# A change to a kernel

A Trainium2 kernel in raw Bass. Each change is traced through the code before it is run; then its result is given, and at the end why.

## The inputs

The reference program's inputs, by name, type and shape:

~~~text
L0_attn_x: float32 [8, 512, 256]
L0_attn_ln_gamma: float32 [256]
L0_attn_ln_beta: float32 [256]
L0_attn_W_in: float32 [1024, 256]
L0_attn_conv_w: float32 [512, 1, 4]
L0_attn_conv_b: float32 [512]
L0_attn_W_out: float32 [256, 512]
L0_attn_A: float32 [16, 16]
L0_attn_Bm: float32 [16, 512]
L0_attn_Cm: float32 [16, 512]
L0_ffn_w1: float32 [8, 256, 1024]
L0_ffn_b1: float32 [8, 1024]
L0_ffn_w2: float32 [8, 1024, 256]
L0_ffn_b2: float32 [8, 256]
L0_ffn_wr: float32 [256, 8]
L0_ffn_br: float32 [8]
L0_c: float32 [8, 256]
L0_wmod: float32 [256, 1536]
~~~

## The kernel

This version passes the check below. Parts that the changes do not touch are left out, as marked.

~~~python
from contextlib import ExitStack
import concourse.bass as bass
from concourse import mybir
F32 = mybir.dt.float32
F32R = mybir.dt.float32r
BF16 = mybir.dt.bfloat16
I32 = mybir.dt.int32
ALU = mybir.AluOpType
ACT = mybir.ActivationFunctionType
AX = mybir.AxisListType
P = 128
EPS = 1e-5
class Step:
    TURN = 1
    def __init__(self, turns, plus):
        self.turns, self.plus = turns, plus
        self.place = plus % self.TURN
        self.turn = turns + plus // self.TURN if plus >= self.TURN else turns
        self.n = turns * self.TURN + plus
    def __add__(self, k):
        return type(self)(self.turns, self.plus + k)
class Batch(Step):
    TURN = 2
class Tile(Step):
    TURN = 4
def bcast(ap, axis, n):
    ap = ap.unsqueeze(axis)
    shape = list(ap.shape)
    shape[axis] = n
    return ap.to_broadcast(shape)
def adaln_mamba_moe(nc, x, gamma, beta, W_in, W_inT, conv_w, conv_b, W_outT, A, AT, BmT, Cm,
                    w1, b1, w2, b2, wr, br, cT, wmod, out):
    B, L, D = x.shape
    T = B * L
    DI = W_outT.shape[0]
    NS = A.shape[0]
    E, _, FF = w1.shape
    KD = D // P
    KC = DI // P
    KF = FF // P
    JT = L // P
    NT = T // P
    CH = P // NS
    NC = L // CH
    LEVELS = NC.bit_length() - 1
    TAPS = conv_w.shape[2]
    SLOTS = (T - E) // P + E
    NM = wmod.shape[1] // D
    GB = (NM - 1) * D
    WE = KD * FF
    FAR = 2 * T
    table = nc.dram_tensor("token_rows", [T, 3 * D], F32).ap()
    mod_dram = nc.dram_tensor("mod_rows", [B, NM * D], F32).ap()
    gb_dram = nc.dram_tensor("gb_rows", [B, D], F32).ap()
    bias_dram = nc.dram_tensor("bias_parts", [3, E * (FF + D)], BF16).ap()
    ctx = ExitStack()
    with ctx:
        def sb(name, shape, dt=F32):
            return ctx.enter_context(nc.sbuf_tensor(name, shape, dt))
        def sem(name):
            return ctx.enter_context(nc.semaphore(name))
        raw = sb("raw", [P, 2, WE + KF * D])
        stage = sb("stage", [P, WE + KF * D])
        w_parts = sb("w_parts", [P, 2, 2, WE + KF * D], F32R)
# ... lines 65 to 112 left out
        cm_t = raw[:, 1, 0:DI]
        w_ga = raw[:, 1, DI + 2 * L:DI + 2 * L + KC * D].rearrange("p (k n) -> p k n", k=KC)
        v_sb = raw[0:NS, 1, DI:DI + L]
        spread = raw[:, 1, DI + L:DI + 2 * L]
        wmod_sb = raw[:, 0, 0:KD * NM * D].rearrange("p (k n) -> p k n", k=KD)
        wx_nat = raw[:, 0, KD * NM * D:4096].rearrange("p (k d) -> p k d", k=KC)
        mod_sb = xh[0:B, :, :, :].rearrange("p a j d -> p (a j d)")[:, 0:NM * D]
        sgn = y_sb[0:B, 0, :]
        silc = y_sb[:, 1, 0:2 * KD * B].rearrange("p (s k b) -> p s k b", s=2, k=KD)
        bmT = y_sb[:, 3, 0:KC * NS].rearrange("p (k s) -> p k s", k=KC)
        NB = E * (FF + D) // P
# ... lines 124 to 132 left out
        r_cmp = h2T.rearrange("p k t -> p (k t)")[:, 256:576]
        after_hot = mods[:, 3 * NT * SLOTS:]
        small = after_hot[:, 0:10 * NT].rearrange("p (v t) -> p v t", v=10)
        r_m1, r_mv, r_m2, r_dif, r_gate, r_slot, r_lo, r_hi = (small[:, i, :] for i in range(8))
        r_int = small[:, 8, :].bitcast(I32)
        r_int2 = small[:, 9, :].bitcast(I32)
        r_cnt2 = sb("r_cnt2", [P, 2])
        r_e = sb("r_e", [P, 6, E + 1])
        hot_lo = [y_sb[:, :, :].rearrange("p k t -> p (k t)").rearrange("p (t m) -> p t m", m=P),
                  xh[:, :, :, :].rearrange("p a j d -> p (a j d)").rearrange("p (t m) -> p t m", m=P)]
        hot_hi = mods[:, 0:NT * SLOTS].rearrange("p (t k) -> p t k", t=NT)
        hot_val = mods[:, NT * SLOTS:3 * NT * SLOTS].rearrange("p (t v k) -> p t v k", t=NT, v=2)
        inv = after_hot[:, 320:398].rearrange("p (v k) -> p v k", v=2)
        idx_f = after_hot[:, 398:476].rearrange("p (v k) -> p v k", v=2)
        idx_i = after_hot[:, 476:554].bitcast(I32).rearrange("p (v k) -> p v k", v=2)
        tile_tab = sb("tile_tab", [1, 4, SLOTS], I32)
        EXPERT, PLACE, OTHER, PART = range(4)
        ek_f = sb("ek_f", [1, 2, SLOTS])
        idx_k = sb("idx_k", [P, Tile.TURN, 2], I32)
        bias = proj[0:3, :].bitcast(BF16)
        bias1 = bias[:, 0:E * FF].rearrange("p (e n) -> p e n", e=E)
        bias2 = bias[:, E * FF:E * (FF + D)].rearrange("p (e n) -> p e n", e=E)
        rows = mods[:, 0:Tile.TURN * 3 * D].rearrange("p (b n) -> p b n", b=Tile.TURN)
        hid = xh[:, :, :, :].rearrange("p a j d -> p a (j d)")
        res = rec[:, 0:2, :].rearrange("p a (b d) -> p (a b) d", b=2)
        banks = [ctx.enter_context(nc.psum_tensor(f"bank{i}", [P, 512], F32)) for i in range(8)]
        ROT, ROTN = 2, 4
        OUT0 = 6
        TR = (0, 7)
        rot = [banks[ROT + i][:, :] for i in range(ROTN)]
        state_ps = banks[1]
        ld_w, ld_small, ld_wmod = sem("ld_w"), sem("ld_small"), sem("ld_wmod")
        ld_x = [sem(f"ld_x{i}") for i in range(2)]
        ld_mp = [sem(f"ld_mp{i}") for i in range(2)]
        ld_cm = sem("ld_cm")
        ld_stage, ld_raw, w_hi, w_lo = sem("ld_stage"), sem("ld_raw"), sem("w_hi"), sem("w_lo")
        st_mod, st_bias, st_rec = sem("st_mod"), sem("st_bias"), sem("st_rec")
        ld_bias = sem("ld_bias")
# ... lines 171 to 186 left out
        ro_d, ro_p, ro_a = sem("ro_d"), sem("ro_p"), sem("ro_a")
        idx_done = sem("idx_done")
        got = [sem(f"got{i}") for i in range(Tile.TURN)]
        put = [sem(f"put{i}") for i in range(Tile.TURN)]
        t1_ps, hT_hi, hT_lo = sem("t1_ps"), sem("hT_hi"), sem("hT_lo")
        f1_ps, hid_done = sem("f1_ps"), sem("hid_done")
        t2_ps, hidT_hi, hidT_lo, f2_ps = sem("t2_ps"), sem("hidT_hi"), sem("hidT_lo"), sem("f2_ps")
        gated, res_done = sem("gated"), sem("res_done")
        def batches(eng, step):
            step(Batch(0, 0), first=True, last=False)
            with eng.Fori(0, B // 2 - 1) as r:
                step(Batch(r, 1), first=False, last=False)
                step(Batch(r, 2), first=False, last=False)
            step(Batch(B // 2 - 1, 1), first=False, last=True)
        def tiles(eng, step):
            turns = (SLOTS - 1) // Tile.TURN
            with eng.Fori(0, turns) as r:
                for p in range(1, Tile.TURN + 1):
                    step(Tile(r, 0) + p)
            for k in range(turns * Tile.TURN + 1, SLOTS):
                step(Tile(0, 0) + k)
        def is_last(k):
            return isinstance(k.n, int) and k.n == SLOTS - 1
        FIRST_TILE, LAST_TILE = Tile(0, 0), Tile(0, 0) + (SLOTS - 1)
        def hold(eng, s, value):
            eng.wait_ge(s, value)
            eng.sem_inc(held, 1)
        def load_expert(eng, dst, e, done):
            eng.dma_start(dst[:, 0:WE].rearrange("p (k n) -> p k n", k=KD),
                          w1[e].rearrange("(k p) n -> p k n", p=P)).then_inc(done, 16)
            eng.dma_start(dst[:, WE:].rearrange("p (k n) -> p k n", k=KF),
                          w2[e].rearrange("(k p) n -> p k n", p=P)).then_inc(done, 16)
        def at(ap, i):
            return ap[:, bass.ds(i, 1)].rearrange("p o n -> p (o n)")
        def lookup(eng, what, k):
            return eng.value_load(tile_tab[0:1, what, bass.ds(k.n, 1)], min_val=0, max_val=(E - 1 if what == EXPERT else 1))
        AHEAD = 1
        def start_ahead(eng, *sems):
            for s in sems:
                eng.sem_inc(s, AHEAD)
        MOD_READY = 15
        BIAS_READY = 20
        POWERS_READY = 35
        N_CONST = 24
        NORM = 10
        NORM_H = NORM + 2
        HOT_READY, DIFF_READY, CNTB_READY, LO_READY, INDEX_READY = 5, 8, 11, 33, 47
        SCAN = LEVELS + 4
        block = ctx.enter_context(nc.Block())
        @block.sync
        def _(sp):
            x_v = x.rearrange("b (j p) d -> b p j d", p=P)
            start_ahead(sp, st_rec)
            def load_in(b):
                sp.dma_start(x_sb[:, b.place], x_v[b.n]).then_inc(ld_x[b.place], 16)
            def load_mod_in(b):
                sp.dma_start(mod_in[:, b.place].rearrange("p v d -> p (v d)"),
                             mod_dram[b.n, 0:3 * D].partition_broadcast(P)).then_inc(ld_x[b.place], 16)
            def load_mod_post(b):
                sp.dma_start(mod_post[:, b.place].rearrange("p v d -> p (v d)"),
                             mod_dram[b.n, 3 * D:GB].partition_broadcast(P)).then_inc(ld_mp[b.place], 16)
            def store_rows(b):
                sp.wait_ge(h2_done, 2 * JT * b.n + 2 * JT)
                sp.dma_start(table.rearrange("(b j p) n -> b p j n", p=P, j=JT)[b.n, :, :, 0:2 * D],
                             rec[:, :, :]).then_inc(st_rec, 16)
# ... lines 252 to 277 left out
            for b in (Batch(0, 0), Batch(0, 1)):
                load_mod_in(b)
                load_mod_post(b)
            sp.wait_ge(w_lo, 2)
            load_expert(sp, stage[:, :], 1, ld_stage)
            for b in range(B):
# ... lines 284 to 287 left out
            def step(i, first, last):
                if first:
                    return
                if not last:
                    sp.wait_ge(xh_done, 2 * i.n)
                    sp.wait_ge(w_ga_done, i.n)
                    load_in(i + 1)
                    load_mod_in(i + 1)
                store_rows(i + -1)
                if not last:
                    load_mod_post(i + 1)
# ... lines 299 to 305 left out
            for e in range(3, E):
                sp.wait_ge(ld_raw, 32 * (e - 2))
                if e >= 4:
                    sp.wait_ge(w_lo, 2 * (e - 1))
                load_expert(sp, raw[:, e % 2], e, ld_raw)
        @block.scalar
        def _(act):
# ... lines 313 to 316 left out
            def first_hi(e):
                act.wait_ge(ld_stage, 32 * (e + 1))
                for h in range(2):
                    act.activation(w_parts[:, e, 0, h * WE:(h + 1) * WE], stage[:, h * WE:(h + 1) * WE],
                                   ACT.Copy).then_inc(w_hi, 1)
            first_hi(0)
            act.wait_ge(ld_small, 16 * 12)
            def trans_out(b):
                for k in range(KD):
                    act.wait_ge(xn_trans, KD * b.n + k + 1)
                    act.activation(xnT[:, k, :], banks[TR[k]][:, :], ACT.Identity, bias=gb_col[:, 1, k:k + 1],
                                   scale=gb_col[:, 0, k:k + 1]).then_inc(xnT_done, 1)
            def v_out(b):
                act.wait_ge(v_ps, b.n + 1)
                act.activation(v_sb, banks[TR[1]][0:NS, :], ACT.Copy).then_inc(v_done, 1)
            def h2_out(b):
                for k in range(KD):
                    act.wait_ge(h2_trans, AHEAD + KD * b.n + k + 1)
                    act.activation(h2T[:, k, :], banks[TR[k]][:, :], ACT.Copy).then_inc(h2T_done, 1)
            def normalize(b, first):
                if not first:
                    act.wait_ge(xn_trans, KD * b.n)
                act.wait_ge(norm_h, NORM_H * (b.n + 1))
                for j in range(JT):
                    act.activation(xn_sb[:, j, :], h_sb[:, j, :], ACT.Identity, bias=shift_h[:, 1, j:j + 1],
                                   scale=mr[:, 1, 1, j:j + 1]).then_inc(xn_done, 1)
# ... lines 343 to 345 left out
            def step(i, first, last):
# ... lines 347 to 351 left out
                for j in range(KC):
                    if j == 2 and not last:
                        normalize(i + 1, False)
                    act.wait_ge(xz_ps, 2 * KC * i.n + KC + j + 1)
                    act.activation(conv[:, j, :], rot[j], ACT.Identity, bias=cb[:, j:j + 1],
# ... lines 357 to 370 left out
            h2_out(Batch(B // 2 - 1, 1))
            act.wait_ge(ro_d, DIFF_READY)
            act.activation(r_gate, r_dif, ACT.Sigmoid).then_inc(ro_a, 1)
            def gelu(k):
                for h in range(2):
                    if not k is FIRST_TILE:
                        act.wait_ge(t2_ps, AHEAD + 2 * (k + -1).n)
                    act.wait_ge(f1_ps, 2 * k.n + h + 1)
                    act.activation(hid[:, k.place % 2, 512 * h:512 * h + 512], banks[1 + 2 * (k.place % 2) + h][:, :],
                                   ACT.Gelu).then_inc(hid_done, 1)
            def hT_out(k):
                act.wait_ge(t1_ps, k.n + 1)
                act.activation(hT[:, k.place % 2, 0, :], banks[0][:, 0:D], ACT.Copy).then_inc(hT_hi, 1)
            def hidT_out(k):
                for h in range(2):
                    act.wait_ge(t2_ps, AHEAD + 2 * k.n + h + 1)
                    act.activation(hidT[:, 0, 512 * h:512 * h + 512], banks[5 + h][:, :], ACT.Copy).then_inc(hidT_hi, 1)
            def part(k):
                with act.If(lookup(act, PART, k) > 0):
                    e, other = lookup(act, EXPERT, k), lookup(act, OTHER, k)
                    act.wait_ge(f2_ps, k.n)
                    act.wait_ge(ld_raw, 32 * e)
                    for h in range(2):
                        act.activation(at(w_parts[:, :, 0, h * WE:(h + 1) * WE], other),
                                       at(raw[:, :, h * WE:(h + 1) * WE], other), ACT.Copy).then_inc(w_hi, 1)
            hT_out(FIRST_TILE)
            hT_out(FIRST_TILE + 1)
            gelu(FIRST_TILE)
            def tile(k):
                hidT_out(k + -1)
                if not is_last(k):
                    hT_out(k + 1)
                gelu(k)
                part(k)
            tiles(act, tile)
            hidT_out(LAST_TILE)
        @block.gpsimd
        def _(pool):
            made = [0]
            def const(ins):
                made[0] += 1
                ins.then_inc(cst, 1)
                pool.wait_ge(cst, made[0])
            const(pool.memset(powers[:, 0, (CH + 1) * NS:], 0.0))
            const(pool.memset(own_row[:, :], 1.0))
            const(pool.affine_select(out=own_row[:, :], in_=own_row[:, :], compare_op=ALU.is_ge, fill=0.0,
                                     base=-NS * (CH - 1), pattern=[[NS, CH]], channel_multiplier=1))
            const(pool.affine_select(out=own_row[:, :], in_=own_row[:, :], compare_op=ALU.is_ge, fill=0.0,
                                     base=NS * CH - 1, pattern=[[-NS, CH]], channel_multiplier=-1))
# ... lines 420 to 434 left out
            for dst, pattern, base, mult in ((iota, [[1, P]], 0, 0), (tok1, [[P, NT]], 1, 1),
                                             (rev, [[-1, E]], E, 0), (k128, [[P, NT]], 0, 0)):
                const(pool.iota(dst[:, :], pattern=pattern, base=base, channel_multiplier=mult,
                                allow_small_or_imprecise_dtypes=True))
            const(pool.memset(r_e[:, 0, E:E + 1], float(T)))
            assert made[0] == N_CONST
# ... lines 441 to 444 left out
                def op(o, a, b_, f):
                    steps[0] += 1
                    pool.tensor_tensor(o, a, b_, f).then_inc(sem, 1)
                def so_far():
                    pool.wait_ge(sem, total * b.n + steps[0])
# ... lines 450 to 471 left out
            def norms_in(b):
                norm(b, stat[:, 0], mr[:, 0], stats_x, norm_x)
                norm(b, stat[:, 1], mr[:, 1], stats_h, norm_h, NORM_H)
            def residual(b, first):
                pool.wait_ge(ld_x[b.place], 32 * (b.turn + 1))
                pool.wait_ge(h_done, 2 * JT * b.n + 2 * JT)
                if not first:
                    pool.wait_ge(x1_done, 2 * (b + -1).n)
                pool.tensor_tensor(xh[:, b.place], h_sb, bcast(mod_in[:, b.place, 2, :], 1, JT),
                                   ALU.mult).then_inc(xh_done, 1)
                pool.wait_ge(xh_done, 2 * b.n + 1)
                pool.tensor_tensor(xh[:, b.place], xh[:, b.place], x_sb[:, b.place],
                                   ALU.add).then_inc(xh_done, 1)
            def first_lo(e):
                for h in range(2):
                    pool.wait_ge(w_hi, 2 * e + h + 1)
                    pool.tensor_tensor(w_parts[:, e, 1, h * WE:(h + 1) * WE], stage[:, h * WE:(h + 1) * WE],
                                       w_parts[:, e, 0, h * WE:(h + 1) * WE].bitcast(F32),
                                       ALU.subtract).then_inc(w_lo, 1)
            first_lo(0)
            norms_in(Batch(0, 0))
            pool.wait_ge(ld_w, 32)
            residual(Batch(0, 0), True)
            def step(i, first, last):
                if not last:
# ... lines 497 to 502 left out
                                   ALU.mult).then_inc(w_ga_done, 1)
                if not last:
                    residual(i + 1, first)
                for j in range(KC):
                    pool.wait_ge(zg_done, KC * i.n + j + 1)
                    pool.wait_ge(t_done, KC * i.n + j + 1)
                    pool.tensor_tensor(y_sb[:, j, :], conv[:, j, :], zg[:, j, :],
                                       ALU.mult).then_inc(y_done, 1)
                if first:
                    first_lo(1)
            batches(pool, step)
            norm(Batch(B // 2 - 1, 1), stat_c, mr[:, 2], stats_p, norm_p)
            pool.wait_ge(st_rec, AHEAD + 16 * B)
            pool.wait_ge(st_mod, 16 * (2 + B))
            pool.wait_ge(ro_d, INDEX_READY)
            def gather(k):
                pool.tensor_copy(idx_k[:, k.place, :],
                                 idx_i[:, :, bass.ds(k.n, 1)].rearrange("p v o -> p (v o)")).then_inc(idx_done, 1)
                hold(pool, idx_done, k.n + 1)
                pool.indirect_dma_start(
                    out=rows[:, k.place, :], out_offset=None, in_=table,
                    in_offset=bass.IndirectOffsetOnAxis(ap=idx_k[:, k.place, 0:1], axis=0)).then_inc(got[k.place], 16)
            def scatter(k):
                hold(pool, res_done, AHEAD + k.n + 1)
                pool.indirect_dma_start(
                    out=out.rearrange("b l d -> (b l) d"),
                    out_offset=bass.IndirectOffsetOnAxis(ap=idx_k[:, k.place, 1:2], axis=0),
                    in_=res[:, k.place, :], in_offset=None,
                    bounds_check=T - 1, oob_is_err=False).then_inc(put[k.place], 16)
            def turn(k):
                scatter(k)
                hold(pool, put[k.place], 16 * (k.turn + 1))
                gather(k + Tile.TURN)
            for k in range(Tile.TURN):
                gather(Tile(0, k))
            whole = (SLOTS - Tile.TURN) // Tile.TURN
            with pool.Fori(0, whole) as r:
                for p in range(Tile.TURN):
                    turn(Tile(r, p))
            for k in range(whole * Tile.TURN, SLOTS - Tile.TURN):
                turn(Tile(0, 0) + k)
            for k in range(SLOTS - Tile.TURN, SLOTS):
                scatter(Tile(0, 0) + k)
            for p in range(Tile.TURN):
                pool.wait_ge(put[p], 16 * ((SLOTS - p + Tile.TURN - 1) // Tile.TURN))
        @block.vector
        def _(dve):
            chained = [0]
            def link(ins, s=su_d):
                chained[0] += 1
                ins.then_inc(s, 1)
                dve.wait_ge(s, chained[0])
            start_ahead(dve, lg_done, res_done, gated)
            dve.wait_ge(su_a, 1)
            link(dve.tensor_tensor(silc[:, 0], silc[:, 0], silc[:, 1], ALU.mult))
            dve.wait_ge(su_p, 1)
            row = [banks[v // 2][0:B, (v % 2) * D:(v % 2) * D + D] for v in range(NM)]
            dst = [mod_sb[:, v * D:(v + 1) * D] for v in range(NM)]
            for v in (0, 3):
                link(dve.tensor_copy(dst[v], row[v]))
            for v in (1, 4):
                link(dve.tensor_scalar(dst[v], row[v], 1.0, None, ALU.add))
            for v in (2, 5):
                link(dve.tensor_scalar(sgn[:, 0:D], row[v], 0.0, 2.0, ALU.is_ge, ALU.mult))
                link(dve.tensor_copy(dst[v], row[v]))
                link(dve.scalar_tensor_tensor(sgn[:, D:2 * D], dst[v], -1.0, dst[v], ALU.mult, ALU.max))
                link(dve.tensor_scalar(sgn[:, D:2 * D], sgn[:, D:2 * D], 0.25, None, ALU.max))
                link(dve.scalar_tensor_tensor(dst[v], sgn[:, 0:D], -1.0, sgn[:, D:2 * D], ALU.add, ALU.mult))
            assert chained[0] == MOD_READY
            dve.wait_ge(ld_small, 16 * 12)
            link(dve.tensor_copy(bias_3[:, 0], bias_raw))
            link(dve.tensor_tensor(bias_rest[:, 0], bias_raw, bias_3[:, 0], ALU.subtract))
            link(dve.tensor_copy(bias_3[:, 1], bias_rest[:, 0]))
            link(dve.tensor_tensor(bias_rest[:, 1], bias_rest[:, 0], bias_3[:, 1], ALU.subtract))
            link(dve.tensor_copy(bias_3[:, 2], bias_rest[:, 1]))
            assert chained[0] == BIAS_READY
# ... lines 579 to 591 left out
            def stats_in(b):
                dve.wait_ge(ld_x[b.place], 32 * (b.turn + 1))
                for j in range(JT):
                    dve.bn_stats(stat[:, 0, j, :], x_sb[:, b.place, j, :]).then_inc(stats_x, 1)
            def modulate_scale(b):
                dve.wait_ge(xh_done, 2 * b.n)
                dve.wait_ge(xn_done, JT * b.n)
                dve.wait_ge(norm_x, NORM * (b.n + 1))
                for j in range(JT):
                    dve.scalar_tensor_tensor(h_sb[:, j, :], x_sb[:, b.place, j, :], mr[:, 0, 0, j:j + 1],
                                             mod_in[:, b.place, 1, :], ALU.subtract, ALU.mult).then_inc(h_done, 1)
            def modulate_shift(b):
                for j in range(JT):
                    dve.wait_ge(h_done, 2 * JT * b.n + j + 1)
                    dve.scalar_tensor_tensor(h_sb[:, j, :], h_sb[:, j, :], mr[:, 0, 1, j:j + 1],
                                             mod_in[:, b.place, 0, :], ALU.mult, ALU.add).then_inc(h_done, 1)
            def stats_h_in(b):
                for j in range(JT):
                    dve.wait_ge(h_done, 2 * JT * b.n + JT + j + 1)
                    dve.bn_stats(stat[:, 1, j, :], h_sb[:, j, :]).then_inc(stats_h, 1)
            def taps(i, j):
                dve.wait_ge(tap0_done, KC * i.n + j + 1)
                for d in range(1, TAPS):
                    if d > 1:
                        dve.wait_ge(conv_done, 3 * KC * i.n + 3 * j + d - 1)
                    dve.scalar_tensor_tensor(conv[:, j, d:], rot[j][:, 0:L - d],
                                             cw[:, j, TAPS - 1 - d:TAPS - d], conv[:, j, d:],
                                             ALU.mult, ALU.add).then_inc(conv_done, 1)
            def chunk_states(i):
                dve.wait_ge(so_ps, KC * i.n)
                dve.wait_ge(loc_ps, i.n + 1)
                dve.tensor_copy(l_state[:, :], state_ps[:, 0:NC]).then_inc(scan_done, 1)
                dve.tensor_copy(e_state[:, :], state_ps[0:NS, 0:NC]).then_inc(scan_done, 1)
            def double(i, lv):
                m = 1 << lv
                dve.wait_ge(scan_ps, (LEVELS + 1) * i.n + lv + 1)
                dve.tensor_tensor(e_state[:, m:], e_state[:, m:], state_ps[0:NS, NC:2 * NC - m],
                                  ALU.add).then_inc(scan_done, 1)
            def all_states(i):
                dve.wait_ge(scan_ps, (LEVELS + 1) * (i.n + 1))
                dve.tensor_tensor(l_state[:, 1:], l_state[:, 1:], state_ps[:, 2 * NC:3 * NC - 1],
                                  ALU.add).then_inc(scan_done, 1)
                dve.wait_ge(scan_done, SCAN * i.n + LEVELS + 3)
                dve.tensor_tensor(spread.rearrange("p (c t) -> p c t", t=CH), bcast(l_state[:, :], 2, CH),
                                  bcast(own_row[:, :], 1, NC), ALU.mult).then_inc(scan_done, 1)
            def add_states(i, j):
                dve.wait_ge(silu_done, KC * i.n + j + 1)
                dve.wait_ge(so_ps, KC * i.n + j + 1)
                dve.tensor_tensor(conv[:, j, :], conv[:, j, :], rot[j], ALU.add).then_inc(t_done, 1)
            def residual_out(b):
                dve.wait_ge(st_rec, AHEAD + 16 * b.n)
                dve.wait_ge(h2_trans, AHEAD + KD * b.n)
                dve.wait_ge(xh_done, 2 * b.n + 2)
                for h in range(2):
                    dve.wait_ge(op_ps, 2 * b.n + h + 1)
                    dve.tensor_tensor(rec[:, 2 * h:2 * h + 2, D:], banks[OUT0 + h][:, :].rearrange("p (j d) -> p j d", j=2),
                                      xh[:, b.place, 2 * h:2 * h + 2, :], ALU.add).then_inc(x1_done, 1)
                for h in range(2):
                    dve.wait_ge(x1_done, 2 * b.n + h + 1)
                    for j in (2 * h, 2 * h + 1):
                        dve.bn_stats(stat_c[:, j, :], rec[:, j, D:]).then_inc(stats_p, 1)
            def modulate_out(b):
                dve.wait_ge(ld_mp[b.place], 16 * (b.turn + 1))
                dve.wait_ge(norm_p, NORM * (b.n + 1))
                for j in range(JT):
                    dve.scalar_tensor_tensor(rec[:, j, 0:D], rec[:, j, D:], mr[:, 2, 0, j:j + 1],
                                             mod_post[:, b.place, 1, :], ALU.subtract, ALU.mult).then_inc(h2_done, 1)
                for j in range(JT):
                    dve.wait_ge(h2_done, 2 * JT * b.n + j + 1)
                    dve.scalar_tensor_tensor(rec[:, j, 0:D], rec[:, j, 0:D], mr[:, 2, 1, j:j + 1],
                                             mod_post[:, b.place, 0, :], ALU.mult, ALU.add).then_inc(h2_done, 1)
            def keep_logits(b):
                dve.wait_ge(lg_ps, b.n + 1)
                dve.tensor_tensor(logits[:, bass.ds(b.n * JT, JT), :],
                                  banks[OUT0][:, 0:JT * E].rearrange("p (j e) -> p j e", j=JT),
                                  bcast(br_sb[:, :], 1, JT), ALU.add).then_inc(lg_done, 1)
# ... lines 668 to 706 left out
            def route(ins):
                link(ins, ro_d)
            lg = logits[:, :, :]
            dve.wait_ge(lg_done, AHEAD + B)
            route(dve.tensor_reduce(r_m1, lg, AX.X, ALU.max))
            route(dve.tensor_tensor(r_val, lg, bcast(r_m1, 2, E), ALU.is_equal))
# ... lines 713 to 732 left out
            route(dve.tensor_reduce(ntile, cmp, AX.X, ALU.add))
            route(dve.tensor_scalar(ntile, ntile, 1.0, None, ALU.max))
            cmp = r_cmp[:, 0:E * E].rearrange("p (e f) -> p e f", e=E)
            route(dve.tensor_tensor(cmp, lt_e[:, :, :], bcast(ntile, 1, E), ALU.mult))
            route(dve.tensor_reduce(first_t, cmp, AX.X, ALU.add))
            route(dve.tensor_tensor(end_t, first_t, ntile, ALU.add))
            route(dve.scalar_tensor_tensor(off, first_t, float(P), start, ALU.mult, ALU.subtract))
            dve.wait_ge(ro_p, 3)
            route(dve.tensor_tensor(r_sum, banks[4][:, 0:2 * P].rearrange("p (e t) -> p e t", e=E),
# ... lines 742 to 744 left out
            route(dve.tensor_copy(r_int, r_slot))
            route(dve.tensor_scalar(r_int2, r_int, P - 1, None, ALU.bitwise_and))
            route(dve.tensor_copy(r_lo, r_int2))
            route(dve.tensor_scalar(r_int2, r_int, P.bit_length() - 1, None, ALU.arith_shift_right))
            route(dve.tensor_copy(r_hi, r_int2))
            route(dve.tensor_tensor(hot_hi, bcast(iota[:, 0:SLOTS], 1, NT), bcast(r_hi, 2, SLOTS), ALU.is_equal))
            route(dve.tensor_tensor(hot_val[:, :, 0, :], hot_hi, bcast(tok1[:, :], 2, SLOTS), ALU.mult))
            dve.wait_ge(ro_a, 1)
            route(dve.tensor_tensor(hot_val[:, :, 1, :], hot_hi, bcast(r_gate, 2, SLOTS), ALU.mult))
            half = NT // 2
            for c in range(2):
                route(dve.tensor_tensor(hot_lo[c], bcast(iota[:, :], 1, half),
                                        bcast(r_lo[:, c * half:(c + 1) * half], 2, P), ALU.is_equal))
            assert chained[0] == LO_READY
            cmp = r_cmp[0:1, 0:SLOTS * E].rearrange("p (k e) -> p k e", k=SLOTS)
            route(dve.tensor_tensor(cmp, bcast(iota[0:1, 0:SLOTS], 2, E), bcast(end_t[0:1, :], 1, SLOTS), ALU.is_ge))
            route(dve.tensor_reduce(ek_f[:, 1, :], cmp, AX.X, ALU.add))
            route(dve.tensor_scalar(ek_f[:, 0, :], ek_f[:, 1, :], float(E - 1), None, ALU.min))
            route(dve.tensor_copy(tile_tab[:, EXPERT, :], ek_f[:, 0, :]))
            route(dve.tensor_scalar(tile_tab[:, PLACE, :], tile_tab[:, EXPERT, :], 1, None, ALU.bitwise_and))
            route(dve.tensor_scalar(tile_tab[:, OTHER, :], tile_tab[:, PLACE, :], 0, None, ALU.is_equal))
            route(dve.tensor_tensor(ek_f[:, 1, 1:], ek_f[:, 0, 1:], ek_f[:, 0, 0:SLOTS - 1], ALU.subtract))
            route(dve.tensor_scalar(ek_f[:, 0, :], ek_f[:, 0, :], float(E - 1), None, ALU.is_lt))
            route(dve.tensor_tensor(tile_tab[:, PART, 1:], ek_f[:, 1, 1:], ek_f[:, 0, 1:], ALU.mult))
            dve.wait_ge(ro_p, 4)
            route(dve.tensor_copy(inv[:, :, :], banks[5][:, 0:2 * SLOTS].rearrange("p (v k) -> p v k", v=2)))
            route(dve.tensor_scalar(idx_f[:, 0, :], inv[:, 0, :], -1.0, 0.0, ALU.add, ALU.max))
            route(dve.tensor_copy(idx_i[:, 0, :], idx_f[:, 0, :]))
            route(dve.tensor_scalar(idx_f[:, 1, :], inv[:, 0, :], 0.0, float(FAR), ALU.is_equal, ALU.mult))
            route(dve.scalar_tensor_tensor(idx_i[:, 1, :], idx_f[:, 1, :], -1.0, inv[:, 0, :], ALU.add, ALU.add))
            assert chained[0] == INDEX_READY
            def hT_low(k):
                dve.wait_ge(hT_hi, k.n + 1)
                dve.tensor_tensor(hT[:, k.place % 2, 1, :], banks[0][:, 0:D], hT[:, k.place % 2, 0, :].bitcast(F32),
                                  ALU.subtract).then_inc(hT_lo, 1)
            def hidT_low(k):
                for h in range(2):
                    dve.wait_ge(hidT_hi, 2 * k.n + h + 1)
                    dve.tensor_tensor(hidT[:, 1, 512 * h:512 * h + 512], banks[5 + h][:, :],
                                      hidT[:, 0, 512 * h:512 * h + 512].bitcast(F32), ALU.subtract).then_inc(hidT_lo, 1)
            def part(k):
                with dve.If(lookup(dve, PART, k) > 0):
                    e, other = lookup(dve, EXPERT, k), lookup(dve, OTHER, k)
                    for h in range(2):
                        dve.wait_ge(w_hi, 2 * e + 3 + h)
                        dve.tensor_tensor(at(w_parts[:, :, 1, h * WE:(h + 1) * WE], other),
                                          at(raw[:, :, h * WE:(h + 1) * WE], other),
                                          at(w_parts[:, :, 0, h * WE:(h + 1) * WE].bitcast(F32), other),
                                          ALU.subtract).then_inc(w_lo, 1)
            def finish(k):
                dve.wait_ge(f2_ps, k.n + 1)
                dve.scalar_tensor_tensor(res[:, k.place, :], banks[7][:, 0:D], inv[:, 1, bass.ds(k.n, 1)],
                                         rows[:, k.place, 2 * D:], ALU.mult, ALU.mult).then_inc(gated, 1)
                dve.wait_ge(gated, AHEAD + k.n + 1)
                dve.tensor_tensor(res[:, k.place, :], res[:, k.place, :], rows[:, k.place, D:2 * D],
                                  ALU.add).then_inc(res_done, 1)
            hT_low(FIRST_TILE)
            hT_low(FIRST_TILE + 1)
            def tile(k):
                hidT_low(k + -1)
                if not is_last(k):
                    hT_low(k + 1)
                finish(k + -1)
                part(k)
            tiles(dve, tile)
            hidT_low(LAST_TILE)
            finish(LAST_TILE)
        @block.tensor
        def _(pe):
            start_ahead(pe, h2_trans, t2_ps)
            pe.wait_ge(su_d, 1)
            for v in range(NM // 2):
                for k in range(KD):
                    mm = pe.matmul(banks[v][0:B, :], silc[:, 0, k, :], wmod_sb[:, k, v * 512:(v + 1) * 512],
                                   start=(k == 0), stop=(k == KD - 1))
            mm.then_inc(su_p, 1)
            pe.wait_ge(ld_small, 16 * 12)
            for c in range(KD):
                for k in range(KC):
                    mm = pe.matmul(banks[3][:, c * NS:(c + 1) * NS], wx_nat[:, k, c * P:(c + 1) * P], bmT[:, k, :],
                                   start=(k == 0), stop=(k == KC - 1))
            mm.then_inc(su_p, 1)
            at_pow = [powers[:, 0, j * NS:(j + 1) * NS] for j in range(CH + 1)]
            a_pow = [powers[:, 1, j * NS:(j + 1) * NS] for j in range(CH)]
            for k in range(2, CH + 1):
                pe.wait_ge(su_d, BIAS_READY + k)
                pe.matmul(banks[4][0:NS, 0:NS], a_pow[CH - 1], at_pow[CH - k + 1], start=True, stop=True)
                pe.matmul(banks[4][0:NS, NS:2 * NS], at_pow[CH - 1], a_pow[CH - k + 1],
                          start=True, stop=True).then_inc(su_p, 1)
            for lv in range(1, LEVELS):
                pe.wait_ge(su_d, BIAS_READY + CH + 1 + lv)
                pe.matmul(banks[4][0:NS, 0:NS], dbl[:, lv - 1, 1], dbl[:, lv - 1, 0], start=True, stop=True)
                pe.matmul(banks[4][0:NS, NS:2 * NS], dbl[:, lv - 1, 0], dbl[:, lv - 1, 1],
                          start=True, stop=True).then_inc(su_p, 1)
            pe.wait_ge(su_d, POWERS_READY)
            pe.wait_ge(ld_w, 32)
            pe.wait_ge(ld_cm, 16 * CH)
            pe.wait_ge(cst, N_CONST)
            def xn_transpose(b, first):
                for k in range(KD):
                    if k == 1 and not first:
                        pe.wait_ge(x1_done, 2 * (b + -1).n)
                    for j in range(JT):
                        if k == 0:
                            pe.wait_ge(xn_done, JT * b.n + j + 1)
                        tr = pe.transpose(banks[TR[k]][:, j * P:(j + 1) * P], xn_sb[:, j, k * P:(k + 1) * P], ident[:, :])
                    tr.then_inc(xn_trans, 1)
            def state_inputs(b):
                pe.wait_ge(xnT_done, KD * (b.n + 1))
                for k in range(KD):
                    mm = pe.matmul(banks[TR[1]][0:NS, :], g_in[:, k, :], xnT[:, k, :], start=(k == 0), stop=(k == KD - 1))
                mm.then_inc(v_ps, 1)
            def local_states(b):
                pe.wait_ge(v_done, b.n + 1)
                for s in range(CH):
                    mm = pe.matmul(state_ps[:, 0:NC], powers[:, 0, (s + 1) * NS:(s + 1) * NS + P], v_sb[:, s::CH],
                                   start=(s == 0), stop=(s == CH - 1))
                mm.then_inc(loc_ps, 1)
            def project(b, j, is_x):
                c = j * P + (0 if is_x else DI)
                for k in range(KD):
                    mm = pe.matmul(rot[j], w_in[:, k, c:c + P], xnT[:, k, :], start=(k == 0), stop=(k == KD - 1))
                mm.then_inc(xz_ps, 1)
            def double(i, lv):
                m = 1 << lv
                hold(pe, scan_done, SCAN * i.n + 2 + lv)
                pe.matmul(state_ps[0:NS, NC:2 * NC - m], dbl[:, lv, 0], e_state[:, 0:NC - m],
                          start=True, stop=True).then_inc(scan_ps, 1)
            def carry_states(i):
                pe.wait_ge(scan_done, SCAN * i.n + 2 + LEVELS)
                pe.matmul(state_ps[:, 2 * NC:3 * NC - 1], powers[:, 0, 0:CH * NS], e_state[:, 0:NC - 1],
                          start=True, stop=True).then_inc(scan_ps, 1)
            def state_out(i, j):
                if j == 0:
                    pe.wait_ge(scan_done, SCAN * (i.n + 1))
                pe.wait_ge(conv_done, 3 * KC * i.n + 3 * j + 3)
                pe.matmul(rot[j], cm_t[:, j * P:(j + 1) * P], spread, start=True, stop=True).then_inc(so_ps, 1)
            def project_out(b, j):
                if j == 0:
                    pe.wait_ge(y_done, KC * (b.n + 1))
                    pe.wait_ge(w_ga_done, b.n + 1)
                    pe.wait_ge(lg_done, AHEAD + b.n)
                for k in range(KC):
                    mm = pe.matmul(banks[OUT0 + j // 2][:, (j % 2) * D:(j % 2 + 1) * D],
                                   y_sb[:, k, j * P:(j + 1) * P], w_ga[:, k, :], start=(k == 0), stop=(k == KC - 1))
                if j % 2 == 1:
                    mm.then_inc(op_ps, 1)
            def h2_transpose(b, v_left):
                pe.wait_ge(h2_done, 2 * JT * (b.n + 1))
                for k in range(KD):
                    if k == 1:
                        pe.wait_ge(v_done, v_left)
                    for j in range(JT):
                        tr = pe.transpose(banks[TR[k]][:, j * P:(j + 1) * P], rec[:, j, k * P:(k + 1) * P], ident[:, :])
                    tr.then_inc(h2_trans, 1)
            def router(b):
                pe.wait_ge(h2T_done, KD * (b.n + 1))
                for j in range(JT):
                    for k in range(KD):
                        mm = pe.matmul(banks[OUT0][:, j * E:(j + 1) * E], h2T[:, k, j * P:(j + 1) * P], wr_sb[:, k, :],
                                       start=(k == 0), stop=(k == KD - 1))
                mm.then_inc(lg_ps, 1)
# ... lines 907 to 910 left out
                def project_x(j):
                    pe.wait_ge(zg_done, KC * i.n + j + 1)
                    project(i, j, True)
# ... lines 914 to 949 left out
            router(Batch(B // 2 - 1, 1))
            pe.wait_ge(ro_d, HOT_READY)
            for c in range(2):
                mm = pe.matmul(banks[2][:, c:c + 1], onehot[:, c * P:(c + 1) * P], ones_bf[:, 0:1], start=True, stop=True)
            mm.then_inc(ro_p, 1)
            pe.wait_ge(ro_d, CNTB_READY)
            for c in range(2):
                mm = pe.matmul(banks[3][:, 0:2 * P], r_cntb[:, c, :], lt_et[:, c, :], start=(c == 0), stop=(c == 1))
            mm.then_inc(ro_p, 1)
            pe.matmul(banks[4][:, 0:2 * P], lt_tok[:, :], onehot, start=True, stop=False)
            for c in range(2):
                mm = pe.matmul(banks[4][:, 0:2 * P], r_cntb[:, c, :], lt_et[:, c, :], start=False, stop=(c == 1))
            mm.then_inc(ro_p, 1)
            for t in range(NT):
                if t % (NT // 2) == 0:
                    pe.wait_ge(ro_d, LO_READY - 1 + t // (NT // 2))
                mm = pe.matmul(banks[5][:, 0:2 * SLOTS], hot_lo[t // (NT // 2)][:, t % (NT // 2), :],
                               hot_val[:, t, :, :].rearrange("p v k -> p (v k)"), start=(t == 0), stop=(t == NT - 1))
            mm.then_inc(ro_p, 1)
            pe.wait_ge(ld_bias, 16)
            pe.wait_ge(ro_d, INDEX_READY)
            def matmul_parts(bank, xT, w, start):
                pe.matmul(bank, xT[0], w[0], start=start, stop=False)
                pe.matmul(bank, xT[0], w[1], start=False, stop=False)
                pe.matmul(bank, xT[1], w[0], start=False, stop=False)
            def turn_in(k):
                if k is not FIRST_TILE:
                    pe.wait_ge(hT_lo, k.n)
                pe.wait_ge(got[k.place], 16 * (k.turn + 1))
                for c in range(KD):
                    tr = pe.transpose(banks[0][:, c * P:(c + 1) * P], rows[:, k.place, c * P:(c + 1) * P], ident[:, :])
                tr.then_inc(t1_ps, 1)
            def up(k):
                e, place = lookup(pe, EXPERT, k), lookup(pe, PLACE, k)
                if k is not FIRST_TILE:
                    pe.wait_ge(hid_done, AHEAD + 2 * (k + -1).n)
                hold(pe, w_lo, 2 * e + 2)
                pe.wait_ge(hT_lo, k.n + 1)
                bw = bias1[:, bass.ds(e, 1), :].rearrange("p o n -> p (o n)")
                for h in range(2):
                    bank = banks[1 + 2 * (k.place % 2) + h][:, :]
                    for c in range(KD):
                        cut = slice(c * FF + 512 * h, c * FF + 512 * h + 512)
                        matmul_parts(bank, [hT[:, k.place % 2, v, c * P:(c + 1) * P] for v in range(2)],
                                     [at(w_parts[:, :, v, cut], place) for v in range(2)], c == 0)
                    pe.matmul(bank, ones_bf[0:3, :], bw[:, 512 * h:512 * h + 512],
                              start=False, stop=True).then_inc(f1_ps, 1)
            def turn_hidden(k):
                hold(pe, hid_done, AHEAD + 2 * (k.n + 1))
                for i in range(KF):
                    tr = pe.transpose(banks[5 + i // 4][:, (i % 4) * P:(i % 4 + 1) * P],
                                      hid[:, k.place % 2, i * P:(i + 1) * P], ident[:, :])
                    if i % 4 == 3:
                        tr.then_inc(t2_ps, 1)
            def down(k):
                e, place = lookup(pe, EXPERT, k), lookup(pe, PLACE, k)
                hold(pe, gated, AHEAD + k.n)
                pe.wait_ge(hidT_lo, 2 * k.n + 2)
                bw = bias2[:, bass.ds(e, 1), :].rearrange("p o n -> p (o n)")
                for i in range(KF):
                    matmul_parts(banks[7][:, 0:D], [hidT[:, v, i * P:(i + 1) * P] for v in range(2)],
                                 [at(w_parts[:, :, v, WE + i * D:WE + (i + 1) * D], place) for v in range(2)], i == 0)
                pe.matmul(banks[7][:, 0:D], ones_bf[0:3, :], bw, start=False, stop=True).then_inc(f2_ps, 1)
            turn_in(FIRST_TILE)
            turn_in(FIRST_TILE + 1)
            up(FIRST_TILE)
            def tile(k):
                turn_hidden(k + -1)
                if not is_last(k):
                    turn_in(k + 1)
                up(k)
                down(k + -1)
            tiles(pe, tile)
            turn_hidden(LAST_TILE)
            down(LAST_TILE)
_INS = ['x', 'ln_gamma', 'ln_beta', 'W_in', 'W_inT', 'conv_w', 'conv_b', 'W_outT', 'A', 'AT', 'BmT', 'Cm',
        'w1', 'b1', 'w2', 'b2', 'wr', 'br', 'cT', 'wmod']
_OUTS = [((8, 512, 256), 'float32')]
def kernel(**inputs):
# ... lines 1029 to 1036 left out
    for name in ('ln_gamma', 'ln_beta', 'conv_b', 'conv_w'):
        a = given[name]
        given[name] = a.reshape((a.shape[0] // P, P) + a.shape[2:]).swapaxes(0, 1)
    nc = _bacc.Bacc("TRN2", target_bir_lowering=False, num_devices=1)
    arrays, args = {}, []
    for name in _INS:
        a = _np.ascontiguousarray(given[name])
        arrays[f"in_{name}_dram"] = a
        args.append(nc.dram_tensor(f"in_{name}_dram", a.shape, _mybir.dt.from_np(a.dtype), kind="ExternalInput").ap())
    for i, (shape, dtype) in enumerate(_OUTS):
        dt = _mybir.dt.from_np(_np.dtype(dtype))
        args.append(nc.dram_tensor(f"out_{i}_dram", shape, dt, kind="ExternalOutput").ap())
# ... lines 1049 to 1052 left out
~~~

## The check

Each version is built for the chip and then run in the instruction-level simulator with its race detector on. The run must end, and the outputs must be finite and agree with the reference within bounds. A version can fail by a data race, a semaphore race, a deadlock, NaN or inf, wrong values, a read of memory that it has not written, or a refusal by the build. The simulator fills memory that was never written with NaN and refuses most reads of bytes that still belong to an earlier tile. The race detector takes semaphore waits and drains, with what follows from them, as order. Queue order serves between TensorE's matmuls and transposes, except in the row-tile case below; on another engine it does not order a compute instruction's write after an earlier compute instruction's read, whatever the distance. It also counts as data races, when nothing orders them, two engines on one PSUM bank and 32-partition quadrant, reads included; two matmuls from different row tiles of one tiling mode into one bank and quadrant; and two Pool instructions in which different Q7 cores both read or both write the same 16 partitions, the cores being counted from each operand's start partition. A wait on an engine's compute instruction covers its earlier compute instructions. Most reads of SBUF or PSUM bytes last written under another tensor's name are refused, padding included.

## Change 1, to the kernel above

~~~diff
--- before.py
+++ after.py
@@ -148,7 +148,7 @@
         tile_tab = sb("tile_tab", [1, 4, SLOTS], I32)
         EXPERT, PLACE, OTHER, PART = range(4)
         ek_f = sb("ek_f", [1, 2, SLOTS])
-        idx_k = sb("idx_k", [P, Tile.TURN, 2], I32)
+        idx_k = sb("idx_k", [P, 2, Tile.TURN], I32)
         bias = proj[0:3, :].bitcast(BF16)
         bias1 = bias[:, 0:E * FF].rearrange("p (e n) -> p e n", e=E)
         bias2 = bias[:, E * FF:E * (FF + D)].rearrange("p (e n) -> p e n", e=E)
@@ -230,7 +230,7 @@
         N_CONST = 24
         NORM = 10
         NORM_H = NORM + 2
-        HOT_READY, DIFF_READY, CNTB_READY, LO_READY, INDEX_READY = 5, 8, 11, 33, 47
+        HOT_READY, DIFF_READY, CNTB_READY, LO_READY, INDEX_READY = 5, 8, 11, 33, 48
         SCAN = LEVELS + 4
         block = ctx.enter_context(nc.Block())
         @block.sync
@@ -385,14 +385,16 @@
                 for h in range(2):
                     act.wait_ge(t2_ps, AHEAD + 2 * k.n + h + 1)
                     act.activation(hidT[:, 0, 512 * h:512 * h + 512], banks[5 + h][:, :], ACT.Copy).then_inc(hidT_hi, 1)
-            def part(k):
+            def part(k, h):
                 with act.If(lookup(act, PART, k) > 0):
                     e, other = lookup(act, EXPERT, k), lookup(act, OTHER, k)
-                    act.wait_ge(f2_ps, k.n)
+                    if h == 0:
+                        act.wait_ge(f1_ps, 2 * k.n)
+                    else:
+                        act.wait_ge(f2_ps, k.n)
                     act.wait_ge(ld_raw, 32 * e)
-                    for h in range(2):
-                        act.activation(at(w_parts[:, :, 0, h * WE:(h + 1) * WE], other),
-                                       at(raw[:, :, h * WE:(h + 1) * WE], other), ACT.Copy).then_inc(w_hi, 1)
+                    act.activation(at(w_parts[:, :, 0, h * WE:(h + 1) * WE], other),
+                                   at(raw[:, :, h * WE:(h + 1) * WE], other), ACT.Copy).then_inc(w_hi, 1)
             hT_out(FIRST_TILE)
             hT_out(FIRST_TILE + 1)
             gelu(FIRST_TILE)
@@ -400,8 +402,9 @@
                 hidT_out(k + -1)
                 if not is_last(k):
                     hT_out(k + 1)
+                part(k + -1, 1)
+                part(k, 0)
                 gelu(k)
-                part(k)
             tiles(act, tile)
             hidT_out(LAST_TILE)
         @block.gpsimd
@@ -515,34 +518,50 @@
             pool.wait_ge(st_rec, AHEAD + 16 * B)
             pool.wait_ge(st_mod, 16 * (2 + B))
             pool.wait_ge(ro_d, INDEX_READY)
+            GATHER, SCATTER = 0, 1
+            def pick(what, k):
+                pool.tensor_copy(idx_k[:, what, k.place:k.place + 1], idx_i[:, what, bass.ds(k.n, 1)]).then_inc(idx_done, 1)
             def gather(k):
-                pool.tensor_copy(idx_k[:, k.place, :],
-                                 idx_i[:, :, bass.ds(k.n, 1)].rearrange("p v o -> p (v o)")).then_inc(idx_done, 1)
-                hold(pool, idx_done, k.n + 1)
                 pool.indirect_dma_start(
                     out=rows[:, k.place, :], out_offset=None, in_=table,
-                    in_offset=bass.IndirectOffsetOnAxis(ap=idx_k[:, k.place, 0:1], axis=0)).then_inc(got[k.place], 16)
+                    in_offset=bass.IndirectOffsetOnAxis(ap=idx_k[:, GATHER, k.place:k.place + 1], axis=0)
+                ).then_inc(got[k.place], 16)
             def scatter(k):
-                hold(pool, res_done, AHEAD + k.n + 1)
                 pool.indirect_dma_start(
                     out=out.rearrange("b l d -> (b l) d"),
-                    out_offset=bass.IndirectOffsetOnAxis(ap=idx_k[:, k.place, 1:2], axis=0),
+                    out_offset=bass.IndirectOffsetOnAxis(ap=idx_k[:, SCATTER, k.place:k.place + 1], axis=0),
                     in_=res[:, k.place, :], in_offset=None,
                     bounds_check=T - 1, oob_is_err=False).then_inc(put[k.place], 16)
-            def turn(k):
+            def turn(k, first=False):
+                if not first:
+                    before = k + -1
+                    hold(pool, put[before.place], 16 * (before.turn + 1))
+                hold(pool, res_done, AHEAD + k.n + 1)
+                pick(GATHER, k + Tile.TURN)
+                pick(SCATTER, k)
+                hold(pool, idx_done, 2 * k.n + Tile.TURN + 2)
+                gather(k + Tile.TURN)
                 scatter(k)
-                hold(pool, put[k.place], 16 * (k.turn + 1))
-                gather(k + Tile.TURN)
+            def leave(k):
+                pool.wait_ge(put[k.place], 16 * k.turn)
+                pick(SCATTER, k)
+                pool.wait_ge(res_done, AHEAD + k.n + 1)
+                pool.wait_ge(idx_done, k.n + 1 + SLOTS)
+                scatter(k)
             for k in range(Tile.TURN):
+                pick(GATHER, Tile(0, k))
+            for k in range(Tile.TURN):
+                pool.wait_ge(idx_done, k + 1)
                 gather(Tile(0, k))
-            whole = (SLOTS - Tile.TURN) // Tile.TURN
+            turn(FIRST_TILE, first=True)
+            whole = (SLOTS - Tile.TURN - 1) // Tile.TURN
             with pool.Fori(0, whole) as r:
-                for p in range(Tile.TURN):
+                for p in range(1, Tile.TURN + 1):
                     turn(Tile(r, p))
-            for k in range(whole * Tile.TURN, SLOTS - Tile.TURN):
+            for k in range(whole * Tile.TURN + 1, SLOTS - Tile.TURN):
                 turn(Tile(0, 0) + k)
             for k in range(SLOTS - Tile.TURN, SLOTS):
-                scatter(Tile(0, 0) + k)
+                leave(Tile(0, 0) + k)
             for p in range(Tile.TURN):
                 pool.wait_ge(put[p], 16 * ((SLOTS - p + Tile.TURN - 1) // Tile.TURN))
         @block.vector
@@ -765,6 +784,7 @@
             route(dve.tensor_scalar(tile_tab[:, OTHER, :], tile_tab[:, PLACE, :], 0, None, ALU.is_equal))
             route(dve.tensor_tensor(ek_f[:, 1, 1:], ek_f[:, 0, 1:], ek_f[:, 0, 0:SLOTS - 1], ALU.subtract))
             route(dve.tensor_scalar(ek_f[:, 0, :], ek_f[:, 0, :], float(E - 1), None, ALU.is_lt))
+            route(dve.tensor_scalar(tile_tab[:, PART, 0:1], tile_tab[:, EXPERT, 0:1], 0, None, ALU.mult))
             route(dve.tensor_tensor(tile_tab[:, PART, 1:], ek_f[:, 1, 1:], ek_f[:, 0, 1:], ALU.mult))
             dve.wait_ge(ro_p, 4)
             route(dve.tensor_copy(inv[:, :, :], banks[5][:, 0:2 * SLOTS].rearrange("p (v k) -> p v k", v=2)))
@@ -782,15 +802,14 @@
                     dve.wait_ge(hidT_hi, 2 * k.n + h + 1)
                     dve.tensor_tensor(hidT[:, 1, 512 * h:512 * h + 512], banks[5 + h][:, :],
                                       hidT[:, 0, 512 * h:512 * h + 512].bitcast(F32), ALU.subtract).then_inc(hidT_lo, 1)
-            def part(k):
+            def part(k, h):
                 with dve.If(lookup(dve, PART, k) > 0):
                     e, other = lookup(dve, EXPERT, k), lookup(dve, OTHER, k)
-                    for h in range(2):
-                        dve.wait_ge(w_hi, 2 * e + 3 + h)
-                        dve.tensor_tensor(at(w_parts[:, :, 1, h * WE:(h + 1) * WE], other),
-                                          at(raw[:, :, h * WE:(h + 1) * WE], other),
-                                          at(w_parts[:, :, 0, h * WE:(h + 1) * WE].bitcast(F32), other),
-                                          ALU.subtract).then_inc(w_lo, 1)
+                    dve.wait_ge(w_hi, 2 * e + 3 + h)
+                    dve.tensor_tensor(at(w_parts[:, :, 1, h * WE:(h + 1) * WE], other),
+                                      at(raw[:, :, h * WE:(h + 1) * WE], other),
+                                      at(w_parts[:, :, 0, h * WE:(h + 1) * WE].bitcast(F32), other),
+                                      ALU.subtract).then_inc(w_lo, 1)
             def finish(k):
                 dve.wait_ge(f2_ps, k.n + 1)
                 dve.scalar_tensor_tensor(res[:, k.place, :], banks[7][:, 0:D], inv[:, 1, bass.ds(k.n, 1)],
@@ -804,10 +823,13 @@
                 hidT_low(k + -1)
                 if not is_last(k):
                     hT_low(k + 1)
+                part(k + -1, 1)
+                part(k, 0)
                 finish(k + -1)
-                part(k)
             tiles(dve, tile)
             hidT_low(LAST_TILE)
+            before = LAST_TILE + -Tile.TURN
+            dve.wait_ge(put[before.place], 16 * (before.turn + 1))
             finish(LAST_TILE)
         @block.tensor
         def _(pe):
@@ -983,7 +1005,7 @@
                 e, place = lookup(pe, EXPERT, k), lookup(pe, PLACE, k)
                 if k is not FIRST_TILE:
                     pe.wait_ge(hid_done, AHEAD + 2 * (k + -1).n)
-                hold(pe, w_lo, 2 * e + 2)
+                hold(pe, w_lo, 2 * e + 1)
                 pe.wait_ge(hT_lo, k.n + 1)
                 bw = bias1[:, bass.ds(e, 1), :].rearrange("p o n -> p (o n)")
                 for h in range(2):
@@ -1004,6 +1026,7 @@
             def down(k):
                 e, place = lookup(pe, EXPERT, k), lookup(pe, PLACE, k)
                 hold(pe, gated, AHEAD + k.n)
+                hold(pe, w_lo, 2 * e + 2)
                 pe.wait_ge(hidT_lo, 2 * k.n + 2)
                 bw = bias2[:, bass.ds(e, 1), :].rearrange("p o n -> p (o n)")
                 for i in range(KF):
~~~

### Trace

1. The diff, in order.
- `idx_k` becomes `[P, 2, Tile.TURN]`.
- `INDEX_READY` goes from 47 to 48.
- ScalarE `part(k, h)` copies one half of `w_parts[other]`, after `f1_ps` (h=0) or `f2_ps` (h=1); it increments `w_hi`.
- ScalarE `tile` calls `part(k-1, 1)` and `part(k, 0)` before `gelu(k)`.
- Pool: `pick`, `turn`, `leave` and new loop bounds; `idx_done`, `put`, `res_done`, `got`, `rows`, `res`.
- VectorE: one new `route` writes `tile_tab[:, PART, 0:1]`.
- VectorE `part(k, h)` is split the same way (`w_hi`, `w_lo`).
- VectorE `tile` moves `part` before `finish`; a `put` wait precedes `finish(LAST_TILE)`.
- TensorE: `up` holds on `w_lo >= 2e+1`; `down` holds on `w_lo >= 2e+2`.

2. Sizes. T=4096, NT=32, D=256. `inv` spans 78 = 2·SLOTS columns, so SLOTS=39 and E=8. The `tiles` loop has turns=9 and covers k=1..36, then 37 and 38.

3. `INDEX_READY`. One `route` is added after LO_READY, so 48 matches the assert. `part(k-1, 1)` at k=1 reads PART[0], which the new line writes as EXPERT·0. The neighbouring `is_equal` line already uses an I32 `tensor_scalar` with immediate 0 and an arithmetic-class op, with the same SBUF int32 operands. ScalarE first looks up PART[0] after `gelu(0)`, which follows `f1_ps`, which follows TensorE's `ro_d >= INDEX_READY`. The read is ordered.

4. Pool counts. The prologue picks bring `idx_done` to 4. `turn(k)` adds two, giving 4+2(k+1) = `2*k.n + TURN + 2`. Turns cover k=0, then whole=34//4=8 gives k=1..32, then 33 and 34. After 35 turns the count is 74. `leave(35)` reaches 75 = 35+1+39, and `leave(38)` reaches 78. `Tile(r, 4)` has place 0 and turn r+1. `before` of `Tile(r, 1)` is `Tile(r, 0)` with turn r. Both are consistent.

5. `idx_k` reuse. `pick(GATHER, k+4)` overwrites the column that gather(k) read. `hold(res_done, k+2)` follows `finish(k)`, `f2_ps`, and `turn_in(k)`'s wait on `got`, so gather(k) has landed. `pick(SCATTER, k)` overwrites the column of scatter(k-4). `turn(k-3)` held on `put` of k-4, and `leave(k)` waits `put[place] >= 16*turn` itself. For leave(38), place 2 has seen scatters 2..34, nine of them, and the wait is 144. Both picks write partitions 0-127 from start partition 0, so each Q7 core keeps its own 16 partitions.

6. `rows` reuse. gather(k+4) overwrites `rows[place]`, last read by `finish(k)`; the hold on `res_done` covers that read. The gather no longer waits for scatter(k), which reads `res` and the SCATTER column only. No overlap arises.

7. `res` reuse. Does `finish(k+4)` write `res[place]` while scatter(k) still reads it? `turn(k+1)` holds on put(k) and then issues gather(k+5). `turn_in(k+5)` waits on `got`, runs in `tile(k+4)`, and precedes `down(k+4)` in `tile(k+5)`. The `f2_ps` increment of `down(k+4)` releases `finish(k+4)`. This chain holds up to k+5=38. For `finish(38)` the new VectorE line waits `put[2] >= 16*(8+1)`, which is scatter(34). That scatter is issued in `turn(34)` and needs only `finish(34)`. The last case is covered and no cycle forms.

8. `put` increments. Scatter(k+4) on one place is issued only after Pool has waited for put(k). VectorE's wait for 144 on `put[2]` precedes `finish(38)`, which precedes scatter(38). Each wait is met by one DMA's completion.

9. Weight reuse, h=0. At the first tile k of expert e, ScalarE overwrites the w1 half of the slot of e-1, last read by `up(k-1)`. `f1_ps >= 2k` counts both halves of `up(k-1)`, which covers it. VectorE's low part follows through `w_hi >= 2e+3`.

10. Weight reuse, h=1. `part(k, 1)` runs in `tile(k+1)` and waits `f2_ps >= k`, which is `down(k-1)`, the last w2 reader. Can this close a cycle? `down(k-1)` needs `finish(k-2)` and `hidT_low(k-1)`, both earlier on VectorE, and `w_lo >= 2e'+2` for its own expert. For experts 0 and 1 that count comes from `first_lo`. For later experts it comes from a `part(j, 1)` with j at or before k-2, in VectorE's tile j+1, which precedes `finish(j)`. With one-tile experts, `up(k+1)` needs `part(k, 0)` from `tile(k)`, which needs only `up(k-1)`. No cycle is found. PART[38]>0 would drop a `part(38, 1)`, but PART needs e<7, and expert 7 always owns a later tile because `ntile >= 1`.

11. Order of counts. Per engine the sequence is part(k,0), part(k,1), then part(k',0) with k' ≥ k+1, since `part(k-1, 1)` precedes `part(k, 0)` in a tile. For e=1 `w_hi` reaches 5, then 6 = 2e+3+h. `w_lo` reaches 2(e+1)+1, then 2(e+1)+2, as `up` and `down` expect. For e=0, `up` now passes at `w_lo >= 1`, the first half from `first_lo(0)`, which is the w1 half it reads. All `w_lo` increments up to 4 come from Pool and the later ones from VectorE. VectorE's fifth follows TensorE's tile work, which follows Pool's gathers, issued after `first_lo(1)` and later Pool waits.

12. `raw` and `ld_raw`. SP overwrites `raw[e%2]` after `w_lo >= 2(e-1)`, the second half of expert e-2, so both halves were read by both engines. ScalarE waits `ld_raw >= 32e` for expert e+1. At h=0 this is unchanged: the load of e+2 needs `w_lo >= 2(e+1)`.

13. The h=1 wait on `ld_raw` and h=0 for short experts. The load of e+2 may be in flight when ScalarE waits for 32e. SP issued it only after its own wait `ld_raw >= 32e`, so the value 32e is reached by the loads up to e+1 alone. The base has the same overlap at its single wait, and SP's wait is the line that fixes which increments meet it. The load of expert 2 and the initial `hid_done` increment are in left-out lines.

14. PSUM. `part` touches no bank. `gelu(k)` and `finish(k-1)` move later within their tiles, and their consumers still wait on `hid_done` and `gated`. `down(k)` holds on `gated >= 1+k` for bank 7. Banks 1-4 are guarded by `up`'s `hid_done` wait, unchanged.

15. Weighing. The counts agree on the first, middle and last trips, and no cycle or unwritten read was found. The riskiest new access is `finish(k+4)` writing `res[place]` after scatter(k). It is closed by `hold(pool, put[before.place], ...)` ahead of the next gather, and by `dve.wait_ge(put[before.place], ...)` for tile 38. A residual risk lies in semaphore-race rules on `ld_raw` and `put`. The forecast is a pass.

Verdict before the run: it passes the check (chance of passing: 77 in 100).

### Result

The version passed the check.

## Why change 1 passed

A near version failed with a data race:

~~~text
RaceCondition: Single-core race (core 0)
WRITE(idx_k) without proper synchronization with prior op READ(idx_k) that updates got0 to 16, but this WRITE only waited on got0 >= 0.
Prior Instruction I-1874 :  PL DMACopy out=[dt.float32@mods_set:[[4608, 128], [1, 768]]] in=[dt.float32@token_rows_set:[[768, 4096], [1, 768]], dt.int32@idx_k_set:[[8, 128], [1, 1]], R[Pool_last_index_1872]] queue=qPoolDynamic mode=Copy oob_is_err=True cce_op=AluOpType.bypass single_packet=False ant_dge_precooked=False  update:S[got0]+=16
Current Instruction I-1887 :  PL TensorCopy out=[dt.int32@idx_k_set:[[8, 128], [1, 1]]] in=[dt.int32@mods_set+4224:[[4608, 128], [1, 1]]]  update:S[idx_done]++1
~~~

From that version to this one:

~~~diff
--- before.py
+++ after.py
@@ -537,11 +537,12 @@
                     before = k + -1
                     hold(pool, put[before.place], 16 * (before.turn + 1))
+                hold(pool, res_done, AHEAD + k.n + 1)
                 pick(GATHER, k + Tile.TURN)
                 pick(SCATTER, k)
-                hold(pool, res_done, AHEAD + k.n + 1)
                 hold(pool, idx_done, 2 * k.n + Tile.TURN + 2)
                 gather(k + Tile.TURN)
                 scatter(k)
             def leave(k):
+                pool.wait_ge(put[k.place], 16 * k.turn)
                 pick(SCATTER, k)
                 pool.wait_ge(res_done, AHEAD + k.n + 1)
~~~

The change holds because every overwrite of an `idx_k` column follows the completion semaphore of the DMA that read it. The rule comes from the check and the message: off TensorE, queue order does not put a compute instruction's write after the read of an earlier compute instruction or DMA.

In the near version `pick(GATHER, k + Tile.TURN)` stood before the `res_done` hold. I-1874 is gather(0), which raises `got0` to 16. I-1887 reads `mods_set+4224`, which is 3·32·39 + 476 + 4, so it is `pick(GATHER, 4)` in `turn(FIRST_TILE, first=True)`. It rewrites the same column having seen only `got0 >= 0`.

Here `hold(pool, res_done, AHEAD + k.n + 1)` comes first. It follows `finish(k)`, which waits on `f2_ps` from `down(k)`. TensorE issues that after `pe.wait_ge(got[k.place], 16 * (k.turn + 1))` in `turn_in(k)`. In the original kernel the copy inside `gather` already came after the `res_done` hold of `scatter(k)`.

The hunk also adds `pool.wait_ge(put[k.place], 16 * k.turn)` to `leave`. It matters for tile 38: no `turn(35)` exists to hold on scatter(34), and `pick(SCATTER, k)` precedes the `res_done` wait. The value is 16·9 = 144. Removing only this line was not run.

The simulator pass settles nothing about the chip.

The trace in hindsight. Step 5 decided it, naming both closing waits. Step 15 ranked `res` reuse riskiest, but the near version broke at `idx_k`.

False details:
- Step 7, "needs only `finish(34)`": scatter(34) also holds on `put[1] >= 144` and `idx_done >= 74`.
- Step 10, "needs only `up(k-1)`": `part(k, 0)` also waits `ld_raw >= 32 * e` and queues behind `part(k + -1, 1)`.
- Step 12, "the load of e+2 needs `w_lo >= 2(e+1)`": for e=1, expert 3's load has no `w_lo` wait (`if e >= 4`).

Steps 13 and 14 rested on left-out lines; step 3's operand check rested on a neighbouring line. The run settles the `ld_raw` and `put` doubts for the simulator.

To carry over. When the staging of indirect-DMA indices is reordered, trace each rewrite of an index column to a wait that follows the completion semaphore of the DMA that last read it. Check the first turn and the tail tiles separately, since the steady-state hold may be missing there.
